# A change to a kernel

A Trainium2 kernel in Tile for eight cores. Each change is traced through the code before it is run; then its result is given, and at the end why.

## The inputs

From the reference program:

~~~python
kernel_name = 'mk_flamingo_gated_d1_seqx_r2_70709e'
~~~

The reference program's inputs, by name, type and shape, before any split over the cores:

~~~text
x: bfloat16 [2, 1024, 2048]
ctx_4096: bfloat16 [2, 2048, 2048]
g_xattn: bfloat16 [1]
g_ffn: bfloat16 [1]
L0_xattn_x1_scale: bfloat16 [1]
L0_xattn_x1_zp: bfloat16 [1]
L0_xattn_x2_scale: bfloat16 [1]
L0_xattn_x2_zp: bfloat16 [1]
L0_ffn_A: bfloat16 [4, 16, 2048]
L0_ffn_B: bfloat16 [4, 2048, 16]
L0_ffn_Wr: bfloat16 [4, 2048]
~~~

## The kernel

This version passes the check below.

~~~python
import concourse.bass as bass
import concourse.tile as tile
from concourse import mybir
from concourse.libnrt import ArmIdentity, get_dma_mask_from_physical
from concourse.masks import make_identity
BF = mybir.dt.bfloat16
F32 = mybir.dt.float32
U16 = mybir.dt.uint16
ALU = mybir.AluOpType
ACTF = mybir.ActivationFunctionType
ENG = mybir.EngineType
AX = mybir.AxisListType
NARM = 128
PA = {a.logical: a.pa for a in (ArmIdentity(k, n=NARM) for k in range(NARM))}
def mask_to(src, dst):
    return get_dma_mask_from_physical(PA[src].phys, PA[dst].phys)
def input_shard_spec():
    return {
        "x": ("core_a", None, None),
        "ctx_4096": ("core_a", None, ("core_b", "hbm")),
        "L0_ffn_B": (None, ("core_b", "hbm"), None),
    }
def kernel(tc, ins, outs):
    nc = tc.nc
    x, ctx = ins["x"], ins["ctx_4096"]
    A, Bm, Wr = ins["L0_ffn_A"], ins["L0_ffn_B"], ins["L0_ffn_Wr"]
    out = outs[0]
    D = 2048
    NT = 8
    NS = 512
    KT = 16
    groups = [list(range(8))]
    import contextlib
    with contextlib.ExitStack() as st:
        cp = st.enter_context(tc.sbuf_pool(name="const", bufs=1))
        big = st.enter_context(tc.sbuf_pool(name="big", bufs=1))
        xp = st.enter_context(tc.sbuf_pool(name="xp", bufs=2))
        qp = st.enter_context(tc.sbuf_pool(name="qp", bufs=2))
        wk = st.enter_context(tc.sbuf_pool(name="wk", bufs=2))
        sm = st.enter_context(tc.sbuf_pool(name="sm", bufs=3))
        ps_a = st.enter_context(tc.psum_pool(name="psa", bufs=2))
        ps_t = st.enter_context(tc.psum_pool(name="pst", bufs=3))
        ps_s = st.enter_context(tc.psum_pool(name="pss", bufs=1))
        pid = nc.sync.partition_id()
        j = pid % 4
        ident = cp.tile([128, 128], BF, name="ident")
        make_identity(nc, ident[:])
        sc = cp.tile([1, 8], BF, name="sc")
        nc.vector.memset(sc[:], 0.0)
        for i, k in enumerate(["L0_xattn_x1_scale", "L0_xattn_x1_zp", "L0_xattn_x2_scale", "L0_xattn_x2_zp", "g_xattn", "g_ffn"]):
            nc.scalar.dma_start(sc[0:1, i:i + 1], ins[k][:].unsqueeze(0))
        ones = cp.tile([1, 128], BF, name="ones")
        nc.vector.memset(ones[:], 1.0)
        scp = ps_s.tile([128, 512], F32, name="small")
        nc.tensor.matmul(scp[:, 0:8], ones[:], sc[:], start=True, stop=True)
        scb = cp.tile([128, 8], F32, name="scb")
        nc.vector.tensor_copy(scb[:], scp[:, 0:8])
        s1, z1, s2, z2 = (scb[:, i:i + 1] for i in range(4))
        inv = cp.tile([128, 2], F32, name="inv")
        nc.vector.reciprocal(inv[:, 0:1], s1)
        nc.vector.reciprocal(inv[:, 1:2], s2)
        th = cp.tile([128, 2], F32, name="th")
        nc.scalar.activation(th[:], scb[:, 4:6], ACTF.Tanh)
        kx = cp.tile([128, 1], F32, name="kx")
        nc.vector.tensor_scalar(kx[:], th[:, 0:1], s1, s2, ALU.mult, ALU.mult)
        kf = cp.tile([128, 1], F32, name="kf")
        nc.vector.tensor_scalar(kf[:], th[:, 1:2], 4.0, None, ALU.mult)
        eps = cp.tile([128, 1], F32, name="eps")
        nc.vector.memset(eps[:], 1e-5)
        q2 = big.tile([128, KT, NS], BF, name="q2")
        ctxv = ctx[0].rearrange("(kt p) n -> p kt n", p=128)
        for c in range(4):
            cc = xp.tile([128, 4, NS], BF, name="cc")
            nc.sync.dma_start(cc[:], ctxv[:, c * 4:(c + 1) * 4, :])
            cu = xp.tile([128, 4, NS], U16, name="cu")
            nc.vector.tensor_scalar(cu[:], cc[:], inv[:, 1:2], z2, ALU.mult, ALU.add)
            nc.vector.tensor_scalar(q2[:, c * 4:(c + 1) * 4, :], cu[:], 255.0, z2, ALU.min, ALU.subtract)
        xr = big.tile([128, NT, NS], BF, name="xr")
        nc.sync.dma_start(xr[:], x[0].rearrange("(t p) c -> p t c", p=128)[:, :, bass.ds(j * NS, NS)])
        wn = big.tile([68, D], BF, name="wn")
        nc.scalar.dma_start(wn[0:64, :], A.rearrange("e r i -> (e r) i"))
        nc.scalar.dma_start(wn[64:68, :], Wr[:, :])
        ws = big.tile([68, NS], BF, name="ws")
        nc.sync.dma_start(ws[0:64, :], A.rearrange("e r i -> (e r) i")[:, bass.ds(j * NS, NS)])
        nc.sync.dma_start(ws[64:68, :], Wr[:, bass.ds(j * NS, NS)])
        wt = cp.tile([128, 4, 68], BF, name="wt")
        for i in range(4):
            tp = ps_t.tile([128, 8, 128], BF, name="tp")
            nc.tensor.transpose(tp[:, 0, 0:68], ws[:, i * 128:(i + 1) * 128], ident[0:68, 0:68])
            nc.vector.tensor_copy(wt[:, i, :], tp[:, 0, 0:68])
        wnf = big.tile([68, 128], F32, name="wnf")
        csum = cp.tile([68, 1], F32, name="csum")
        nc.vector.reduce_sum(csum[:], wn[:], axis=AX.X)
        nc.vector.memset(wnf[:], 1.0)
        nc.vector.tensor_scalar(wnf[:], wnf[:], csum[:], None, ALU.mult)
        idf = cp.tile([128, 128], F32, name="idf")
        nc.vector.tensor_copy(idf[:], ident[:])
        csp = ps_s.tile([128, 512], F32, name="small")
        nc.tensor.matmul(csp[:, 0:68], wnf[:], idf[0:68, 0:68], start=True, stop=True)
        cs = cp.tile([128, 68], F32, name="cs")
        nc.scalar.copy(cs[:], csp[:, 0:68])
        bn = big.tile([128, 4, 4, 16], BF, name="bn")
        for e in range(4):
            nc.scalar.dma_start(bn[:, e, :, :], Bm[e].rearrange("(p o) r -> p o r", p=128))
        bt = cp.tile([64, NS], BF, name="bt")
        bnr = big.tile([128, 4, 4, 16], BF, name="bnr")
        nc.vector.tensor_copy(bnr[:].rearrange("p o e r -> p e o r"), bn[:])
        for o in range(4):
            tp = ps_t.tile([128, 8, 128], BF, name="tp")
            nc.tensor.transpose(tp[0:64, 0, :], bnr[:, o, :, :].rearrange("p e r -> p (e r)"), ident[:])
            nc.vector.tensor_copy(bt[:].rearrange("k (p o) -> k p o", o=4)[:, :, o], tp[0:64, 0, :])
        pay = [cp.tile([128, 70], F32, name=f"pay{t}") for t in range(NT)]
        rcv = [cp.tile([128, 3, 70], F32, name=f"rcv{t}") for t in range(NT)]
        gath = [big.tile([128, 8, NS], BF, name=f"gath{t}") for t in range(NT)]
        with tc.collective(replica_groups=groups, sems=2 * NT,
                           shared_outs=[r[:] for r in rcv] + [g[:] for g in gath]) as cc_:
            def send_stats(t):
                for arm in tc.SwitchCoreId([ENG.Pool], n=NARM):
                    me = arm.logical
                    grp = me - me % 4
                    for d in range(1, 4):
                        to = grp + (me % 4 + d) % 4
                        cc_.remote_dma(rcv[t][:, d - 1, :], pay[t][:], remote_sem=cc_.sems[t],
                                       pid=PA[to].pnc, routing_id=PA[to].rid, dma_engine_mask=mask_to(me, to))
                cc_.wait_inc(cc_.sems[t], 48, acquire=[rcv[t][:]])
            def send_out(t, ot):
                for arm in tc.SwitchCoreId([ENG.Pool, ENG.SP], n=NARM):
                    me = arm.logical
                    root = me - me % 8
                    cc_.remote_dma(gath[t][:, me % 8, :], ot[:], remote_sem=cc_.sems[NT + t],
                                   pid=PA[root].pnc, routing_id=PA[root].rid, dma_engine_mask=mask_to(me, root))
                    if me == root:
                        total = sum(bin(mask_to(root + r, root)).count("1") for r in range(8))
                        cc_.wait_inc(cc_.sems[NT + t], total, acquire=[gath[t][:]])
                        for b in range(2):
                            nc.sync.dma_start(out[b, t * 128:(t + 1) * 128, :], gath[t][:, b * 4:(b + 1) * 4, :].rearrange("p r c -> p (r c)"))
            for t in range(NT):
                xt = xp.tile([128, D], BF, name="xt")
                nc.sync.dma_start(xt[:], x[0, t * 128:(t + 1) * 128, :])
                stt = sm.tile([128, 4, 6], F32, name="stt")
                for i in range(4):
                    nc.vector.bn_stats(stt[:, i, :], xt[:, i * 512:(i + 1) * 512])
                mv = sm.tile([128, 2], F32, name="mv")
                nc.vector.bn_aggr(mv[:], stt[:].rearrange("p a b -> p (a b)"))
                sd = sm.tile([128, 1], F32, name="sd")
                nc.scalar.activation(sd[:], mv[:, 1:2], ACTF.Sqrt, bias=eps[:])
                rs = sm.tile([128, 1], F32, name="rs")
                nc.vector.reciprocal(rs[:], sd[:])
                qa = sm.tile([128, 1], F32, name="qa")
                nc.vector.tensor_scalar(qa[:], rs[:], inv[:, 0:1], None, ALU.mult)
                qb = sm.tile([128, 1], F32, name="qb")
                nc.vector.tensor_tensor(qb[:], mv[:, 0:1], qa[:], ALU.mult)
                nc.vector.tensor_tensor(qb[:], z1, qb[:], ALU.subtract)
                xu = xp.tile([128, D], U16, name="xu")
                nc.vector.tensor_scalar(xu[:], xt[:], qa[:], qb[:], ALU.mult, ALU.add)
                xq = xp.tile([128, D], BF, name="xq")
                nc.vector.tensor_scalar(xq[:], xu[:], 255.0, z1, ALU.min, ALU.subtract)
                q1 = qp.tile([128, KT, 128], BF, name="q1")
                for h in range(2):
                    tp = ps_t.tile([128, 8, 128], BF, name="tp")
                    for i in range(8):
                        nc.tensor.transpose(tp[:, i, :], xq[:, (h * 8 + i) * 128:(h * 8 + i + 1) * 128], ident[:])
                    nc.scalar.copy(q1[:, h * 8:(h + 1) * 8, :], tp[:])
                at = ps_a.tile([128, NS], F32, name="at")
                for k in range(KT):
                    nc.tensor.matmul(at[:], q1[:, k, :], q2[:, k, :], start=(k == 0), stop=(k == KT - 1))
                x2 = wk.tile([128, NS], F32, name="x2")
                nc.vector.scalar_tensor_tensor(x2[:], at[:], kx[:], xr[:, t, :], ALU.mult, ALU.add)
                x2b = wk.tile([128, NS], BF, name="x2b")
                nc.scalar.activation(x2b[:], x2[:], ACTF.Copy, accum_out=pay[t][:, 68:69])
                sqj = wk.tile([128, NS], BF, name="sqj")
                nc.scalar.activation(sqj[:], x2[:], ACTF.Square, accum_out=pay[t][:, 69:70])
                tp = ps_t.tile([128, 8, 128], BF, name="tp")
                for i in range(4):
                    nc.tensor.transpose(tp[:, i, :], x2b[:, i * 128:(i + 1) * 128], ident[:])
                x2t = wk.tile([128, 4, 128], BF, name="x2t")
                nc.scalar.copy(x2t[:], tp[:, 0:4, :])
                mp = ps_s.tile([128, 512], F32, name="small")
                for i in range(4):
                    nc.tensor.matmul(mp[:, 0:68], x2t[:, i, :], wt[:, i, :], start=(i == 0), stop=(i == 3))
                nc.scalar.copy(pay[t][:, 0:68], mp[:, 0:68])
                send_stats(t)
                tot = sm.tile([128, 70], F32, name="tot")
                nc.vector.reduce_sum(tot[:], rcv[t][:].rearrange("p s c -> p c s"), axis=AX.X)
                nc.vector.tensor_tensor(tot[:], tot[:], pay[t][:], ALU.add)
                mq = sm.tile([128, 2], F32, name="mq")
                nc.vector.tensor_scalar(mq[:], tot[:, 68:70], 1.0 / D, None, ALU.mult)
                nm = sm.tile([128, 2], F32, name="nm")
                nc.vector.tensor_scalar(nm[:, 0:1], mq[:, 0:1], -1.0, None, ALU.mult)
                nc.vector.scalar_tensor_tensor(nm[:, 1:2], mq[:, 0:1], nm[:, 0:1], mq[:, 1:2], ALU.mult, ALU.add)
                nc.scalar.activation(nm[:, 1:2], nm[:, 1:2], ACTF.Sqrt, bias=eps[:])
                r2 = sm.tile([128, 1], F32, name="r2")
                nc.vector.reciprocal(r2[:], nm[:, 1:2])
                y = sm.tile([128, 68], F32, name="y")
                nc.vector.scalar_tensor_tensor(y[:], cs[:], nm[:, 0:1], tot[:, 0:68], ALU.mult, ALU.add)
                l8 = sm.tile([128, 8], F32, name="l8")
                nc.vector.memset(l8[:, 4:8], -3.0e38)
                nc.vector.tensor_scalar(l8[:, 0:4], y[:, 64:68], r2[:], None, ALU.mult)
                m8 = sm.tile([128, 8], F32, name="m8")
                nc.vector.max(m8[:], l8[:])
                nm1 = sm.tile([128, 1], F32, name="nm1")
                nc.vector.tensor_scalar(nm1[:], m8[:, 0:1], -1.0, None, ALU.mult)
                ex = sm.tile([128, 4], F32, name="ex")
                nc.scalar.activation(ex[:], l8[:, 0:4], ACTF.Exp, bias=nm1[:])
                ge = sm.tile([128, 4], F32, name="ge")
                sg = sm.tile([128, 1], F32, name="sg")
                nc.vector.scalar_tensor_tensor(ge[:], l8[:, 0:4], m8[:, 1:2], ex[:], ALU.is_ge, ALU.mult, accum_out=sg[:])
                rg = sm.tile([128, 1], F32, name="rg")
                nc.vector.reciprocal(rg[:], sg[:])
                nc.vector.tensor_scalar(rg[:], rg[:], r2[:], kf[:], ALU.mult, ALU.mult)
                nc.vector.tensor_scalar(ge[:], ge[:], rg[:], None, ALU.mult)
                gm = sm.tile([128, 4, 16], BF, name="gm")
                nc.vector.tensor_tensor(gm[:], y[:, 0:64].rearrange("p (e r) -> p e r", e=4), ge[:].unsqueeze(2).to_broadcast([128, 4, 16]), ALU.mult)
                tp2 = ps_t.tile([128, 8, 128], BF, name="tp")
                nc.tensor.transpose(tp2[0:64, 0, :], gm[:].rearrange("p e r -> p (e r)"), ident[:])
                gt = sm.tile([64, 128], BF, name="gt")
                nc.scalar.copy(gt[:], tp2[0:64, 0, :])
                dl = ps_a.tile([128, NS], F32, name="dl")
                nc.tensor.matmul(dl[:], gt[:], bt[:], start=True, stop=True)
                ot = wk.tile([128, NS], BF, name="ot")
                nc.vector.tensor_tensor(ot[:], dl[:], x2[:], ALU.add)
                send_out(t, ot)
~~~

## The check

Each version is built for the chip and then run in the instruction-level simulator with its race detector on. The run must end, and the outputs must be finite and agree with the reference within bounds. A version can fail by a data race, a semaphore race, a deadlock, NaN or inf, wrong values, a read of memory that it has not written, or a refusal by the build. The simulator fills memory that was never written with NaN and refuses most reads of bytes that still belong to an earlier tile. Tile gives a tile its slot at its first write; tiles of one tag take their slots in the order in which the code first writes them, while other ready work may be reordered; a deadlock over slots is found when the kernel is built. The race detector takes semaphore waits and drains, with what follows from them, as order. Queue order serves between TensorE's matmuls and transposes, except in the row-tile case below; on another engine it does not order a compute instruction's write after an earlier compute instruction's read, whatever the distance. It also counts as data races, when nothing orders them, two engines on one PSUM bank and 32-partition quadrant, reads included; two matmuls from different row tiles of one tiling mode into one bank and quadrant; and two Pool instructions in which different Q7 cores both read or both write the same 16 partitions, the cores being counted from each operand's start partition. A wait on an engine's compute instruction covers its earlier compute instructions. Most reads of SBUF or PSUM bytes last written under another tensor's name are refused, padding included.

## Change 1, to the kernel above

~~~diff
--- before.py
+++ after.py
@@ -1,3 +1,4 @@
+import contextlib
 import concourse.bass as bass
 import concourse.tile as tile
 from concourse import mybir
@@ -12,6 +13,10 @@
 AX = mybir.AxisListType
 NARM = 128
 PA = {a.logical: a.pa for a in (ArmIdentity(k, n=NARM) for k in range(NARM))}
+D = 2048
+NT = 8
+NS = 512
+SSQ, MID, NEGM, POSM, LOG, PW = 0, 1, 65, 66, 67, 71
 def mask_to(src, dst):
     return get_dma_mask_from_physical(PA[src].phys, PA[dst].phys)
 def input_shard_spec():
@@ -25,198 +30,317 @@
     x, ctx = ins["x"], ins["ctx_4096"]
     A, Bm, Wr = ins["L0_ffn_A"], ins["L0_ffn_B"], ins["L0_ffn_Wr"]
     out = outs[0]
-    D = 2048
-    NT = 8
-    NS = 512
-    KT = 16
     groups = [list(range(8))]
-    import contextlib
     with contextlib.ExitStack() as st:
         cp = st.enter_context(tc.sbuf_pool(name="const", bufs=1))
-        big = st.enter_context(tc.sbuf_pool(name="big", bufs=1))
-        xp = st.enter_context(tc.sbuf_pool(name="xp", bufs=2))
-        qp = st.enter_context(tc.sbuf_pool(name="qp", bufs=2))
-        wk = st.enter_context(tc.sbuf_pool(name="wk", bufs=2))
-        sm = st.enter_context(tc.sbuf_pool(name="sm", bufs=3))
+        w2 = st.enter_context(tc.sbuf_pool(name="w2", bufs=2))
+        w3 = st.enter_context(tc.sbuf_pool(name="w3", bufs=3))
         ps_a = st.enter_context(tc.psum_pool(name="psa", bufs=2))
-        ps_t = st.enter_context(tc.psum_pool(name="pst", bufs=3))
-        ps_s = st.enter_context(tc.psum_pool(name="pss", bufs=1))
-        pid = nc.sync.partition_id()
-        j = pid % 4
-        ident = cp.tile([128, 128], BF, name="ident")
+        ps_d = st.enter_context(tc.psum_pool(name="psd", bufs=1))
+        ps_q = st.enter_context(tc.psum_pool(name="psq", bufs=1))
+        ps_t = st.enter_context(tc.psum_pool(name="pst", bufs=2))
+        ps_s = st.enter_context(tc.psum_pool(name="pss", bufs=2))
+        def T(name, shape, dt=F32):
+            return cp.tile(shape, dt, name=name)
+        sc = T("sc", [1, 8], BF)
+        nc.vector.memset(sc[:], 0.0)
+        for i, k in enumerate(["L0_xattn_x1_scale", "L0_xattn_x2_scale", "L0_xattn_x1_zp", "L0_xattn_x2_zp", "g_xattn", "g_ffn"]):
+            nc.gpsimd.dma_start(sc[0:1, i:i + 1], ins[k][:].unsqueeze(0))
+        xt = [T(f"xt{t}", [128, NS], BF) for t in range(2)] + [T("xtr", [128, 6, NS], BF)]
+        cc = [T(f"cc{q}", [128, 4, NS], BF) for q in range(4)]
+        xr = T("xr", [128, NT, NS], BF)
+        wn = T("wn", [68, D], BF)
+        ws = T("ws", [68, NS], BF)
+        bn = T("bn", [128, 4, 4, 16], BF)
+        own = x[0].rearrange("(t j r) (q c) -> j (r q) t c", j=4, r=32, q=4)
+        Af = A.rearrange("e r i -> (e r) i")
+        for arm in tc.SwitchCoreId([ENG.SP], n=NARM):
+            j = arm.logical % 4
+            nc.sync.dma_start(xt[0][:], own[j, :, 0, :])
+            nc.sync.dma_start(xt[1][:], own[j, :, 1, :])
+        ctxv = ctx[0].rearrange("(q i p) n -> q p i n", q=4, p=128)
+        for q in range(4):
+            nc.sync.dma_start(cc[q][:], ctxv[q])
+        for arm in tc.SwitchCoreId([ENG.SP], n=NARM):
+            j = arm.logical % 4
+            nc.sync.dma_start(xt[2][:], own[j, :, 2:8, :])
+            nc.sync.dma_start(ws[0:64, :], Af[:, j * NS:(j + 1) * NS])
+            nc.sync.dma_start(ws[64:68, :], Wr[:, j * NS:(j + 1) * NS])
+            nc.sync.dma_start(xr[:], x[0].rearrange("(t p) c -> p t c", p=128)[:, :, j * NS:(j + 1) * NS])
+        nc.sync.dma_start(wn[0:64, :], Af)
+        nc.sync.dma_start(wn[64:68, :], Wr[:, :])
+        for e in range(4):
+            nc.sync.dma_start(bn[:, e, :, :], Bm[e].rearrange("(p o) r -> p o r", p=128))
+        ident = T("ident", [128, 128], BF)
         make_identity(nc, ident[:])
-        sc = cp.tile([1, 8], BF, name="sc")
-        nc.vector.memset(sc[:], 0.0)
-        for i, k in enumerate(["L0_xattn_x1_scale", "L0_xattn_x1_zp", "L0_xattn_x2_scale", "L0_xattn_x2_zp", "g_xattn", "g_ffn"]):
-            nc.scalar.dma_start(sc[0:1, i:i + 1], ins[k][:].unsqueeze(0))
-        ones = cp.tile([1, 128], BF, name="ones")
+        mk = T("mk", [128, 128])
+        nc.gpsimd.memset(mk[:], 0.25)
+        nc.gpsimd.affine_select(out=mk[:], in_=mk[:], compare_op=ALU.is_ge, fill=0.0, base=0,
+                                pattern=[[-4, 32], [0, 4]], channel_multiplier=1)
+        nc.gpsimd.affine_select(out=mk[:], in_=mk[:], compare_op=ALU.is_ge, fill=0.0, base=3,
+                                pattern=[[4, 32], [0, 4]], channel_multiplier=-1)
+        ones = T("ones", [1, 128], BF)
         nc.vector.memset(ones[:], 1.0)
-        scp = ps_s.tile([128, 512], F32, name="small")
+        zz = T("zz", [128, NS], BF)
+        nc.vector.memset(zz[:], 0.0)
+        eps = T("eps", [128, 1])
+        nc.vector.memset(eps[:], 1e-5)
+        tots = [T(f"tot{t}", [128, PW + 4]) for t in range(NT)]
+        for t in range(NT):
+            nc.gpsimd.memset(tots[t][:, PW:PW + 4], -3.0e38)
+        wt = T("wt", [128, 4, 70], BF)
+        nc.gpsimd.memset(wt[:, :, 64:65], -1.0 / D)
+        nc.gpsimd.memset(wt[:, :, 65:66], 1.0 / D)
+        scb = T("scb", [128, 8])
+        inv = T("inv", [128, 2])
+        z1, z2 = scb[:, 2:3], scb[:, 3:4]
+        kx = T("kx", [128, 1])
+        kf = T("kf", [128, 1])
+        q2 = cc
+        bt = T("bt", [64, NS], BF)
+        q1 = [T(f"q1_{t}", [128, 4, 32, 4, 4], BF) for t in range(NT)]
+        rcv = [T(f"rcv{t}", [128, 4, PW]) for t in range(NT)]
+        gath = [T(f"gath{t}", [128, 8, NS], BF) for t in range(NT)]
+        st.enter_context(tc.manual_schedule(engines={ENG.PE, ENG.DVE, ENG.Activation, ENG.Pool, ENG.SP}))
+        cx = st.enter_context(tc.collective(replica_groups=groups, sems=3 * NT,
+                                            shared_outs=[b[:] for b in q1 + rcv + gath]))
+        def group_send(sem, src, dst):
+            for arm in tc.SwitchCoreId([ENG.Pool], n=NARM):
+                me = arm.logical
+                grp = me - me % 4
+                dsts = [bass.Dst(dst[:, me % 4], rid=PA[p].rid, pnc=PA[p].pnc, write_sem=sem.sem)
+                        for p in range(grp, grp + 4)]
+                masks = {mask_to(me, p) for p in range(grp, grp + 4)}
+                cx.remote_dma_fused([bass.RemoteDMATransfer(dma_engine_mask=min(masks, key=lambda m: bin(m).count("1")),
+                                                            src=bass.Src(src), dsts=dsts)])
+            cx.wait_inc(sem, 64, acquire=[dst[:]])
+        def root_send(t, ot):
+            sem = cx.sems[2 * NT + t]
+            for arm in tc.SwitchCoreId([ENG.Pool, ENG.SP], n=NARM):
+                me = arm.logical
+                root = me - me % 8
+                cx.remote_dma(gath[t][:, me % 8, :], ot[:], remote_sem=sem,
+                              pid=PA[root].pnc, routing_id=PA[root].rid, dma_engine_mask=mask_to(me, root))
+                if me == root:
+                    total = sum(bin(mask_to(root + r, root)).count("1") for r in range(8))
+                    cx.wait_inc(sem, total, acquire=[gath[t][:]])
+                    for b in range(2):
+                        nc.sync.dma_start(out[b, t * 128:(t + 1) * 128, :],
+                                          gath[t][:, b * 4:(b + 1) * 4, :].rearrange("p r c -> p (r c)"))
+        dum = ps_d.tile([128, NS], F32, name="dl")
+        def warm(n):
+            for _ in range(n):
+                nc.tensor.matmul(dum[:], zz[:, 0:128], zz[:], start=True, stop=True)
+        prep = {}
+        def prep_stats(ts):
+            n = len(ts)
+            u = ts[0]
+            mv = T(f"mv{u}", [128, n, 2])
+            for i, t in enumerate(ts):
+                src = xt[t][:] if t < 2 else xt[2][:, t - 2, :]
+                s6 = T(f"bs{t}", [128, 6])
+                nc.vector.bn_stats(s6[:], src)
+                nc.vector.bn_aggr(mv[:, i, :], s6[:])
+            sq = T(f"psq{u}", [128, n])
+            nc.vector.tensor_tensor(sq[:], mv[:, :, 0], mv[:, :, 0], ALU.mult)
+            nc.vector.tensor_tensor(mv[:, :, 1], mv[:, :, 1], sq[:], ALU.add)
+            pst = ps_s.tile([128, 128], F32, name="small")
+            nc.tensor.matmul(pst[:, 0:2 * n], mk[:], mv[:].rearrange("p a b -> p (a b)"), start=True, stop=True)
+            pm = pst[:, 0:2 * n].rearrange("p (a b) -> p a b", b=2)
+            m = T(f"pm{u}", [128, n])
+            nc.vector.tensor_copy(m[:], pm[:, :, 0])
+            m2 = T(f"pm2{u}", [128, n])
+            nc.vector.tensor_tensor(m2[:], m[:], m[:], ALU.mult)
+            v = T(f"pv{u}", [128, n])
+            nc.vector.tensor_tensor(v[:], pm[:, :, 1], m2[:], ALU.subtract)
+            nc.vector.tensor_scalar(v[:], v[:], 0.0, None, ALU.max)
+            lv = T(f"plv{u}", [128, n])
+            nc.scalar.activation(lv[:], v[:], ACTF.Ln, bias=eps[:])
+            rs = T(f"prs{u}", [128, n])
+            nc.scalar.activation(rs[:], lv[:], ACTF.Exp, scale=-0.5)
+            prep[u] = (m, rs)
+        def prep_quant(ts):
+            n = len(ts)
+            u = ts[0]
+            m, rs = prep[u]
+            qa = T(f"qa{u}", [128, n])
+            nc.vector.tensor_scalar(qa[:], rs[:], inv[:, 0:1], None, ALU.mult)
+            qb = T(f"qb{u}", [128, n])
+            nc.vector.tensor_tensor(qb[:], m[:], qa[:], ALU.mult)
+            nc.vector.tensor_scalar(qb[:], qb[:], -1.0, z1, ALU.mult, ALU.add)
+            for i, t in enumerate(ts):
+                prep["ab", t] = qa[:, i:i + 1], qb[:, i:i + 1]
+        def prep_send(t):
+            qa, qb = prep["ab", t]
+            src = xt[t][:] if t < 2 else xt[2][:, t - 2, :]
+            xu = w2.tile([128, NS], U16, name="xu")
+            nc.vector.tensor_scalar(xu[:], src, qa, qb, ALU.mult, ALU.add)
+            xq = w2.tile([128, NS], BF, name="xq")
+            nc.vector.tensor_scalar(xq[:], xu[:], 255.0, z1, ALU.min, ALU.subtract)
+            tp = ps_q.tile([128, 4, 128], BF, name="tq")
+            for i in range(4):
+                nc.tensor.transpose(tp[:, i, :], xq[:, i * 128:(i + 1) * 128], ident[:])
+            qu = w3.tile([128, 32, 4, 4], BF, name="qu")
+            nc.scalar.copy(qu[:].rearrange("p r i q -> p i r q"), tp[:].rearrange("p i (r q) -> p i r q", q=4))
+            group_send(cx.sems[t], qu[:], q1[t])
+        def ctx_quant(q):
+            cu = w2.tile([128, 4, NS], U16, name="cu")
+            nc.vector.tensor_scalar(cu[:], cc[q][:], inv[:, 1:2], z2, ALU.mult, ALU.add)
+            nc.vector.tensor_scalar(q2[q][:], cu[:], 255.0, z2, ALU.min, ALU.subtract)
+        acc, x2b, x2t, pays, gs = {}, {}, {}, {}, {}
+        def main(t, q):
+            if q == 0:
+                acc[t] = ps_a.tile([128, NS], F32, name="at")
+            for i in range(4):
+                nc.tensor.matmul(acc[t][:], q1[t][:].rearrange("p j r i q -> p (j r) i q")[:, :, i, q], q2[q][:, i, :],
+                                 start=(q == 0 and i == 0), stop=(q == 3 and i == 3))
+        def s1(t):
+            x2b[t] = w3.tile([128, NS], BF, name="x2b")
+            nc.vector.scalar_tensor_tensor(x2b[t][:], acc[t][:], kx[:], xr[:, t, :], ALU.mult, ALU.add)
+        def s2(t):
+            pays[t] = T(f"pay{t}", [128, PW])
+            tp = ps_t.tile([128, 4, 128], BF, name="tp")
+            for i in range(4):
+                nc.tensor.transpose(tp[:, i, :], x2b[t][:, i * 128:(i + 1) * 128], ident[:])
+            x2t[t] = w2.tile([128, 4, 128], BF, name="x2t")
+            nc.scalar.copy(x2t[t][:], tp[:])
+            sqj = w2.tile([128, NS], BF, name="sqj")
+            nc.scalar.activation(sqj[:], x2b[t][:], ACTF.Square, scale=float(D) ** -0.5, accum_out=pays[t][:, SSQ:SSQ + 1])
+        def s3(t):
+            mp = ps_s.tile([128, 128], F32, name="small")
+            for i in range(4):
+                nc.tensor.matmul(mp[:, 0:70], x2t[t][:, i, :], wt[:, i, :], start=(i == 0), stop=(i == 3))
+            nc.vector.tensor_copy(pays[t][:, 1:PW], mp[:, 0:70])
+            group_send(cx.sems[NT + t], pays[t][:], rcv[t])
+        def g1(t):
+            y = tots[t]
+            nc.vector.reduce_sum(y[:, 0:PW], rcv[t][:].rearrange("p s c -> p c s"), axis=AX.X)
+            nv = T(f"nv{t}", [128, 1])
+            nc.vector.tensor_scalar(nv[:], y[:, NEGM:NEGM + 1], y[:, POSM:POSM + 1], None, ALU.mult)
+            nc.vector.tensor_scalar(nv[:], nv[:], y[:, SSQ:SSQ + 1], 0.0, ALU.add, ALU.max)
+            lv = T(f"lv{t}", [128, 1])
+            nc.scalar.activation(lv[:], nv[:], ACTF.Ln, bias=eps[:])
+            rs = T(f"rs{t}", [128, 1])
+            nc.scalar.activation(rs[:], lv[:], ACTF.Exp, scale=-0.5)
+            m8 = T(f"m8{t}", [128, 8])
+            nc.vector.max(m8[:], y[:, LOG:LOG + 8])
+            dd = T(f"dd{t}", [128, 4])
+            nc.vector.tensor_scalar(dd[:], y[:, LOG:LOG + 4], m8[:, 0:1], None, ALU.subtract)
+            ex = T(f"ex{t}", [128, 4])
+            nc.scalar.activation(ex[:], dd[:], ACTF.Exp, scale=rs[:])
+            gs[t] = (m8, rs, ex)
+        def g2(t):
+            y = tots[t]
+            m8, rs, ex = gs[t]
+            ge = T(f"ge{t}", [128, 4])
+            sg = T(f"sg{t}", [128, 1])
+            nc.vector.scalar_tensor_tensor(ge[:], y[:, LOG:LOG + 4], m8[:, 1:2], ex[:], ALU.is_ge, ALU.mult, accum_out=sg[:])
+            gm = T(f"gm{t}", [128, 4, 16], BF)
+            nc.vector.tensor_tensor(gm[:], y[:, MID:MID + 64].rearrange("p (e r) -> p e r", e=4),
+                                    ge[:].unsqueeze(2).to_broadcast([128, 4, 16]), ALU.mult)
+            f = T(f"f{t}", [128, 1])
+            nc.vector.reciprocal(f[:], sg[:])
+            nc.vector.tensor_scalar(f[:], f[:], rs[:], kf[:], ALU.mult, ALU.mult)
+            gs[t] = (gm, f)
+        def s5(t):
+            gm, f = gs[t]
+            tp = ps_t.tile([128, 4, 128], BF, name="tp")
+            nc.tensor.transpose(tp[0:64, 0, :], gm[:].rearrange("p e r -> p (e r)"), ident[:])
+            gt = T(f"gt{t}", [64, 128], BF)
+            nc.scalar.copy(gt[:], tp[0:64, 0, :])
+            gs[t] = (gt, f)
+        def s6(t):
+            gt, f = gs[t]
+            dl = ps_d.tile([128, NS], F32, name="dl")
+            nc.tensor.matmul(dl[:], gt[:], bt[:], start=True, stop=True)
+            ot = w3.tile([128, NS], BF, name="ot")
+            nc.vector.scalar_tensor_tensor(ot[:], dl[:], f[:], x2b[t][:], ALU.mult, ALU.add)
+            root_send(t, ot)
+        warm(2)
+        scp = ps_s.tile([128, 128], F32, name="small")
         nc.tensor.matmul(scp[:, 0:8], ones[:], sc[:], start=True, stop=True)
-        scb = cp.tile([128, 8], F32, name="scb")
         nc.vector.tensor_copy(scb[:], scp[:, 0:8])
-        s1, z1, s2, z2 = (scb[:, i:i + 1] for i in range(4))
-        inv = cp.tile([128, 2], F32, name="inv")
-        nc.vector.reciprocal(inv[:, 0:1], s1)
-        nc.vector.reciprocal(inv[:, 1:2], s2)
-        th = cp.tile([128, 2], F32, name="th")
-        nc.scalar.activation(th[:], scb[:, 4:6], ACTF.Tanh)
-        kx = cp.tile([128, 1], F32, name="kx")
-        nc.vector.tensor_scalar(kx[:], th[:, 0:1], s1, s2, ALU.mult, ALU.mult)
-        kf = cp.tile([128, 1], F32, name="kf")
-        nc.vector.tensor_scalar(kf[:], th[:, 1:2], 4.0, None, ALU.mult)
-        eps = cp.tile([128, 1], F32, name="eps")
-        nc.vector.memset(eps[:], 1e-5)
-        q2 = big.tile([128, KT, NS], BF, name="q2")
-        ctxv = ctx[0].rearrange("(kt p) n -> p kt n", p=128)
-        for c in range(4):
-            cc = xp.tile([128, 4, NS], BF, name="cc")
-            nc.sync.dma_start(cc[:], ctxv[:, c * 4:(c + 1) * 4, :])
-            cu = xp.tile([128, 4, NS], U16, name="cu")
-            nc.vector.tensor_scalar(cu[:], cc[:], inv[:, 1:2], z2, ALU.mult, ALU.add)
-            nc.vector.tensor_scalar(q2[:, c * 4:(c + 1) * 4, :], cu[:], 255.0, z2, ALU.min, ALU.subtract)
-        xr = big.tile([128, NT, NS], BF, name="xr")
-        nc.sync.dma_start(xr[:], x[0].rearrange("(t p) c -> p t c", p=128)[:, :, bass.ds(j * NS, NS)])
-        wn = big.tile([68, D], BF, name="wn")
-        nc.scalar.dma_start(wn[0:64, :], A.rearrange("e r i -> (e r) i"))
-        nc.scalar.dma_start(wn[64:68, :], Wr[:, :])
-        ws = big.tile([68, NS], BF, name="ws")
-        nc.sync.dma_start(ws[0:64, :], A.rearrange("e r i -> (e r) i")[:, bass.ds(j * NS, NS)])
-        nc.sync.dma_start(ws[64:68, :], Wr[:, bass.ds(j * NS, NS)])
-        wt = cp.tile([128, 4, 68], BF, name="wt")
-        for i in range(4):
-            tp = ps_t.tile([128, 8, 128], BF, name="tp")
-            nc.tensor.transpose(tp[:, 0, 0:68], ws[:, i * 128:(i + 1) * 128], ident[0:68, 0:68])
-            nc.vector.tensor_copy(wt[:, i, :], tp[:, 0, 0:68])
-        wnf = big.tile([68, 128], F32, name="wnf")
-        csum = cp.tile([68, 1], F32, name="csum")
-        nc.vector.reduce_sum(csum[:], wn[:], axis=AX.X)
-        nc.vector.memset(wnf[:], 1.0)
-        nc.vector.tensor_scalar(wnf[:], wnf[:], csum[:], None, ALU.mult)
-        idf = cp.tile([128, 128], F32, name="idf")
-        nc.vector.tensor_copy(idf[:], ident[:])
-        csp = ps_s.tile([128, 512], F32, name="small")
-        nc.tensor.matmul(csp[:, 0:68], wnf[:], idf[0:68, 0:68], start=True, stop=True)
-        cs = cp.tile([128, 68], F32, name="cs")
-        nc.scalar.copy(cs[:], csp[:, 0:68])
-        bn = big.tile([128, 4, 4, 16], BF, name="bn")
-        for e in range(4):
-            nc.scalar.dma_start(bn[:, e, :, :], Bm[e].rearrange("(p o) r -> p o r", p=128))
-        bt = cp.tile([64, NS], BF, name="bt")
-        bnr = big.tile([128, 4, 4, 16], BF, name="bnr")
-        nc.vector.tensor_copy(bnr[:].rearrange("p o e r -> p e o r"), bn[:])
-        for o in range(4):
-            tp = ps_t.tile([128, 8, 128], BF, name="tp")
-            nc.tensor.transpose(tp[0:64, 0, :], bnr[:, o, :, :].rearrange("p e r -> p (e r)"), ident[:])
-            nc.vector.tensor_copy(bt[:].rearrange("k (p o) -> k p o", o=4)[:, :, o], tp[0:64, 0, :])
-        pay = [cp.tile([128, 70], F32, name=f"pay{t}") for t in range(NT)]
-        rcv = [cp.tile([128, 3, 70], F32, name=f"rcv{t}") for t in range(NT)]
-        gath = [big.tile([128, 8, NS], BF, name=f"gath{t}") for t in range(NT)]
-        with tc.collective(replica_groups=groups, sems=2 * NT,
-                           shared_outs=[r[:] for r in rcv] + [g[:] for g in gath]) as cc_:
-            def send_stats(t):
-                for arm in tc.SwitchCoreId([ENG.Pool], n=NARM):
-                    me = arm.logical
-                    grp = me - me % 4
-                    for d in range(1, 4):
-                        to = grp + (me % 4 + d) % 4
-                        cc_.remote_dma(rcv[t][:, d - 1, :], pay[t][:], remote_sem=cc_.sems[t],
-                                       pid=PA[to].pnc, routing_id=PA[to].rid, dma_engine_mask=mask_to(me, to))
-                cc_.wait_inc(cc_.sems[t], 48, acquire=[rcv[t][:]])
-            def send_out(t, ot):
-                for arm in tc.SwitchCoreId([ENG.Pool, ENG.SP], n=NARM):
-                    me = arm.logical
-                    root = me - me % 8
-                    cc_.remote_dma(gath[t][:, me % 8, :], ot[:], remote_sem=cc_.sems[NT + t],
-                                   pid=PA[root].pnc, routing_id=PA[root].rid, dma_engine_mask=mask_to(me, root))
-                    if me == root:
-                        total = sum(bin(mask_to(root + r, root)).count("1") for r in range(8))
-                        cc_.wait_inc(cc_.sems[NT + t], total, acquire=[gath[t][:]])
-                        for b in range(2):
-                            nc.sync.dma_start(out[b, t * 128:(t + 1) * 128, :], gath[t][:, b * 4:(b + 1) * 4, :].rearrange("p r c -> p (r c)"))
-            for t in range(NT):
-                xt = xp.tile([128, D], BF, name="xt")
-                nc.sync.dma_start(xt[:], x[0, t * 128:(t + 1) * 128, :])
-                stt = sm.tile([128, 4, 6], F32, name="stt")
-                for i in range(4):
-                    nc.vector.bn_stats(stt[:, i, :], xt[:, i * 512:(i + 1) * 512])
-                mv = sm.tile([128, 2], F32, name="mv")
-                nc.vector.bn_aggr(mv[:], stt[:].rearrange("p a b -> p (a b)"))
-                sd = sm.tile([128, 1], F32, name="sd")
-                nc.scalar.activation(sd[:], mv[:, 1:2], ACTF.Sqrt, bias=eps[:])
-                rs = sm.tile([128, 1], F32, name="rs")
-                nc.vector.reciprocal(rs[:], sd[:])
-                qa = sm.tile([128, 1], F32, name="qa")
-                nc.vector.tensor_scalar(qa[:], rs[:], inv[:, 0:1], None, ALU.mult)
-                qb = sm.tile([128, 1], F32, name="qb")
-                nc.vector.tensor_tensor(qb[:], mv[:, 0:1], qa[:], ALU.mult)
-                nc.vector.tensor_tensor(qb[:], z1, qb[:], ALU.subtract)
-                xu = xp.tile([128, D], U16, name="xu")
-                nc.vector.tensor_scalar(xu[:], xt[:], qa[:], qb[:], ALU.mult, ALU.add)
-                xq = xp.tile([128, D], BF, name="xq")
-                nc.vector.tensor_scalar(xq[:], xu[:], 255.0, z1, ALU.min, ALU.subtract)
-                q1 = qp.tile([128, KT, 128], BF, name="q1")
-                for h in range(2):
-                    tp = ps_t.tile([128, 8, 128], BF, name="tp")
-                    for i in range(8):
-                        nc.tensor.transpose(tp[:, i, :], xq[:, (h * 8 + i) * 128:(h * 8 + i + 1) * 128], ident[:])
-                    nc.scalar.copy(q1[:, h * 8:(h + 1) * 8, :], tp[:])
-                at = ps_a.tile([128, NS], F32, name="at")
-                for k in range(KT):
-                    nc.tensor.matmul(at[:], q1[:, k, :], q2[:, k, :], start=(k == 0), stop=(k == KT - 1))
-                x2 = wk.tile([128, NS], F32, name="x2")
-                nc.vector.scalar_tensor_tensor(x2[:], at[:], kx[:], xr[:, t, :], ALU.mult, ALU.add)
-                x2b = wk.tile([128, NS], BF, name="x2b")
-                nc.scalar.activation(x2b[:], x2[:], ACTF.Copy, accum_out=pay[t][:, 68:69])
-                sqj = wk.tile([128, NS], BF, name="sqj")
-                nc.scalar.activation(sqj[:], x2[:], ACTF.Square, accum_out=pay[t][:, 69:70])
-                tp = ps_t.tile([128, 8, 128], BF, name="tp")
-                for i in range(4):
-                    nc.tensor.transpose(tp[:, i, :], x2b[:, i * 128:(i + 1) * 128], ident[:])
-                x2t = wk.tile([128, 4, 128], BF, name="x2t")
-                nc.scalar.copy(x2t[:], tp[:, 0:4, :])
-                mp = ps_s.tile([128, 512], F32, name="small")
-                for i in range(4):
-                    nc.tensor.matmul(mp[:, 0:68], x2t[:, i, :], wt[:, i, :], start=(i == 0), stop=(i == 3))
-                nc.scalar.copy(pay[t][:, 0:68], mp[:, 0:68])
-                send_stats(t)
-                tot = sm.tile([128, 70], F32, name="tot")
-                nc.vector.reduce_sum(tot[:], rcv[t][:].rearrange("p s c -> p c s"), axis=AX.X)
-                nc.vector.tensor_tensor(tot[:], tot[:], pay[t][:], ALU.add)
-                mq = sm.tile([128, 2], F32, name="mq")
-                nc.vector.tensor_scalar(mq[:], tot[:, 68:70], 1.0 / D, None, ALU.mult)
-                nm = sm.tile([128, 2], F32, name="nm")
-                nc.vector.tensor_scalar(nm[:, 0:1], mq[:, 0:1], -1.0, None, ALU.mult)
-                nc.vector.scalar_tensor_tensor(nm[:, 1:2], mq[:, 0:1], nm[:, 0:1], mq[:, 1:2], ALU.mult, ALU.add)
-                nc.scalar.activation(nm[:, 1:2], nm[:, 1:2], ACTF.Sqrt, bias=eps[:])
-                r2 = sm.tile([128, 1], F32, name="r2")
-                nc.vector.reciprocal(r2[:], nm[:, 1:2])
-                y = sm.tile([128, 68], F32, name="y")
-                nc.vector.scalar_tensor_tensor(y[:], cs[:], nm[:, 0:1], tot[:, 0:68], ALU.mult, ALU.add)
-                l8 = sm.tile([128, 8], F32, name="l8")
-                nc.vector.memset(l8[:, 4:8], -3.0e38)
-                nc.vector.tensor_scalar(l8[:, 0:4], y[:, 64:68], r2[:], None, ALU.mult)
-                m8 = sm.tile([128, 8], F32, name="m8")
-                nc.vector.max(m8[:], l8[:])
-                nm1 = sm.tile([128, 1], F32, name="nm1")
-                nc.vector.tensor_scalar(nm1[:], m8[:, 0:1], -1.0, None, ALU.mult)
-                ex = sm.tile([128, 4], F32, name="ex")
-                nc.scalar.activation(ex[:], l8[:, 0:4], ACTF.Exp, bias=nm1[:])
-                ge = sm.tile([128, 4], F32, name="ge")
-                sg = sm.tile([128, 1], F32, name="sg")
-                nc.vector.scalar_tensor_tensor(ge[:], l8[:, 0:4], m8[:, 1:2], ex[:], ALU.is_ge, ALU.mult, accum_out=sg[:])
-                rg = sm.tile([128, 1], F32, name="rg")
-                nc.vector.reciprocal(rg[:], sg[:])
-                nc.vector.tensor_scalar(rg[:], rg[:], r2[:], kf[:], ALU.mult, ALU.mult)
-                nc.vector.tensor_scalar(ge[:], ge[:], rg[:], None, ALU.mult)
-                gm = sm.tile([128, 4, 16], BF, name="gm")
-                nc.vector.tensor_tensor(gm[:], y[:, 0:64].rearrange("p (e r) -> p e r", e=4), ge[:].unsqueeze(2).to_broadcast([128, 4, 16]), ALU.mult)
-                tp2 = ps_t.tile([128, 8, 128], BF, name="tp")
-                nc.tensor.transpose(tp2[0:64, 0, :], gm[:].rearrange("p e r -> p (e r)"), ident[:])
-                gt = sm.tile([64, 128], BF, name="gt")
-                nc.scalar.copy(gt[:], tp2[0:64, 0, :])
-                dl = ps_a.tile([128, NS], F32, name="dl")
-                nc.tensor.matmul(dl[:], gt[:], bt[:], start=True, stop=True)
-                ot = wk.tile([128, NS], BF, name="ot")
-                nc.vector.tensor_tensor(ot[:], dl[:], x2[:], ALU.add)
-                send_out(t, ot)
+        nc.vector.reciprocal(inv[:], scb[:, 0:2])
+        warm(3)
+        prep_stats([0])
+        ctx_quant(0)
+        prep_quant([0])
+        warm(4)
+        prep_send(0)
+        prep_stats([1])
+        ctx_quant(1)
+        prep_quant([1])
+        warm(2)
+        prep_send(1)
+        ga = T("ga", [128, 2])
+        nc.vector.scalar_tensor_tensor(ga[:], scb[:, 4:6], -1.0, scb[:, 4:6], ALU.mult, ALU.max)
+        te = T("te", [128, 2])
+        nc.scalar.activation(te[:], ga[:], ACTF.Exp, scale=-2.0)
+        tn = T("tn", [128, 2])
+        nc.vector.tensor_scalar(tn[:], te[:], -1.0, 1.0, ALU.mult, ALU.add)
+        nc.vector.tensor_scalar(te[:], te[:], 1.0, None, ALU.add)
+        nc.vector.reciprocal(te[:], te[:])
+        nc.vector.tensor_tensor(tn[:], tn[:], te[:], ALU.mult)
+        sgn = T("sgn", [128, 2])
+        nc.vector.tensor_scalar(sgn[:], scb[:, 4:6], 0.0, 2.0, ALU.is_ge, ALU.mult)
+        nc.vector.tensor_scalar(sgn[:], sgn[:], -1.0, None, ALU.add)
+        nc.vector.tensor_tensor(tn[:], tn[:], sgn[:], ALU.mult)
+        nc.vector.tensor_scalar(kx[:], tn[:, 0:1], scb[:, 0:1], scb[:, 1:2], ALU.mult, ALU.mult)
+        nc.vector.tensor_scalar(kf[:], tn[:, 1:2], 4.0, None, ALU.mult)
+        ctx_quant(2)
+        ctx_quant(3)
+        def weights():
+            csum = T("csum", [68, 1])
+            nc.scalar.activation(wn[:], wn[:], ACTF.Copy, scale=1.0 / D, accum_out=csum[:])
+            wc = T("wc", [68, NS], BF)
+            nc.vector.tensor_scalar(wc[:], ws[:], csum[:], None, ALU.subtract)
+            tp = ps_t.tile([128, 4, 128], BF, name="tp")
+            for i in range(4):
+                nc.tensor.transpose(tp[:, i, 0:68], wc[:, i * 128:(i + 1) * 128], ident[0:68, 0:68])
+            nc.vector.tensor_copy(wt[:, :, 0:64], tp[:, :, 0:64])
+            nc.vector.tensor_copy(wt[:, :, 66:70], tp[:, :, 64:68])
+        def expert_out():
+            bnr = T("bnr", [128, 4, 4, 16], BF)
+            nc.vector.tensor_copy(bnr[:].rearrange("p o e r -> p e o r"), bn[:])
+            tp = ps_t.tile([128, 4, 128], BF, name="tp")
+            for o in range(4):
+                nc.tensor.transpose(tp[0:64, o, :], bnr[:, o, :, :].rearrange("p e r -> p (e r)"), ident[:])
+            nc.scalar.copy(bt[:].rearrange("k (p o) -> k o p", o=4), tp[0:64, :, :])
+        for t in range(NT + 2):
+            a, b = t - 1, t - 2
+            live = t < NT
+            if live:
+                main(t, 0)
+            if 0 <= b:
+                g1(b)
+            if 0 <= a < NT:
+                s1(a)
+                s2(a)
+            if live:
+                main(t, 1)
+            if t == 1:
+                weights()
+            if 0 <= b:
+                g2(b)
+            if 0 <= a < NT:
+                s3(a)
+            if live:
+                main(t, 2)
+            if 0 <= b:
+                s5(b)
+            if live:
+                main(t, 3)
+            if t == 1:
+                expert_out()
+            if 0 <= b:
+                s6(b)
+            if t == 0:
+                prep_stats([2, 3])
+                prep_quant([2, 3])
+                prep_send(2)
+            if t == 1:
+                prep_send(3)
+                prep_stats([4, 5, 6, 7])
+                prep_quant([4, 5, 6, 7])
+            if 2 <= t < 6:
+                prep_send(t + 2)
~~~

### Trace

1. Hunks in order.
   - Imports and constants: `D`, `NT`, `NS` become module-level. `SSQ, MID, NEGM, POSM, LOG, PW = 0, 1, 65, 66, 67, 71` are the payload columns.
   - Pools: SBUF `const`, `w2`, `w3`. PSUM `psa` 2, `psd` 1, `psq` 1, `pst` 2, `pss` 2.
   - Loads: scalar order becomes scales, zps, gates. `xt`, `xr` and `ws` load inside `SwitchCoreId` arms; `cc`, `wn`, `bn` load outside.
   - Constants: `mk`, `zz`, `tots`, a 70-column `wt`.
   - Collective: `sems=3 * NT`, with `q1`, `rcv`, `gath` shared; manual schedule on five engines; `group_send` fused to four cores.
   - Helpers `prep_*`, `main`, `s1`, `s2`, `s3`, `s5`, `s6`, `g1`, `g2`, then a staggered loop of `NT + 2` trips.

2. Does PSUM fit? `psa` 2 (`at`), `psd` 1 (`dl`), `psq` 1 (`tq`, 1024 B), `pst` 2 (`tp`), `pss` 2 (`small`) make 8 banks, exactly the eight that the Trainium skill gives on its PSUM page.

3. Does SBUF fit? Large tiles per partition: `gath` 65536, `q1` 32768, `cc` 16384, `rcv` about 9216, `xr` 8192, `xt` 8192, `wn` 4096, `tots` about 2560, `pay` about 2304, other constants about 6500. That is near 156,000. `w2` is 2 x (1024+1024+4096+1024+1024) = 16384; `w3` is 3 x 3072 = 9216. With some kilobytes of small tiles this stays under 190,000, and about 212,992 is usable. It closes.

4. Does the token split agree with the matmul? `own = x[0].rearrange("(t j r) (q c) -> j (r q) t c", ...)`: partition 4r+q holds token t*128+j*32+r, columns q*512 to q*512+511. The merge is legal, since r steps 2048 = 4 x 512. Transposed block i gives rows q*512+i*128+c'. `qu` is [c', r, i, q], and core j's copy lands in `q1[t][:, j]`. `main` takes `"p j r i q -> p (j r) i q"`, where j steps 512 and r steps 16, so they merge over 32 rows. The right side `q2[q][:, i, :]` holds context row q*512+i*128+p. For q=3, i=3 both are rows 1920..2047. Output partition j*32+r matches `xr[:, t, :]`.

5. Are the first statistics right? The two `affine_select` calls keep 0.25 where p-4r>=0 and 3-p+4r>=0, so `mk` averages each run of four partitions. `mv` holds mean and var+mean², so the matmul gives mean and E[x²] per token on all four partitions. `v = E2 - m2`, clamped, then exp(-0.5 ln(v+eps)) equals the old reciprocal square root. `qb = -m*qa + z1` matches the old form. The only PSUM operand in the subtraction is `pm`; `m2` is SBUF, so the two-PSUM-input trap does not apply.

6. Scalar columns: `inv` is the reciprocal of columns 0:2, the scales. `z1, z2` are columns 2 and 3, and `kx` multiplies columns 0 and 1. Tanh is (1-e)/(1+e) with e=exp(-2|g|), times a sign from `is_ge`. At g=0 it gives 0. Correct.

7. Is every payload column written, and does it mean what `g1` expects? `wt` 0:64 and 66:70 come from `weights`; 64 and 65 are -1/D and 1/D. `pays[t][:, 1:PW]` takes 70 columns, so MID is 1..64, NEGM 65, POSM 66, LOG 67..70. SSQ comes from Square with scale D**-0.5. After `reduce_sum` over four slots, NEGM*POSM = -mean², and adding SSQ gives variance. `wc = ws - csum` centres the weights, which replaces the old `cs` correction. The max reads columns 67..74; 71..74 were set to -3e38. `tots` is 75 wide, so the read ends at the edge. The final scaling by `f = rs*kf/sg` was moved after the matmul, which is linear.

8. Precision: the residual is now bf16 `x2b` rather than F32 `x2`. The output was already bf16, so this adds about one rounding. The bounds are not printed, but the size is that of the output rounding itself.

9. Semaphore counts. Indices t, 8+t, 16+t stay below 24, one use each. The old wait was 48 for three peers, so a peer mask carried 16. Now `cx.wait_inc(sem, 64, ...)` expects four times 16, the self send included. Could the minimum mask have fewer bits? Peer masks have 16 by the passing count; the self mask and the fused increment rule are not printed. A self mask below 16 would starve the wait. The Trainium skill says a local DMA posts 16 and does not treat fused sends. This remains an unprinted dependence, not a shown fault.

10. Can Pool waits close a cross-core cycle? All eight cores run the same order: `q1` sends 0, 1, 2, then in trip 1 stats 0 and send 3, then in trip 2 stats 1, output 0, send 4. Each send precedes its own wait, and peers need nothing later from the waiter. The root's output wait needs only the same-numbered send elsewhere. No cycle.

11. Is each tile available under manual order? Trip 0: `main(0)` uses `q1[0]`, and `prep_send(2)` follows. Trip 1: `weights` sits before `s3(0)`, and `expert_out` before `s6(0)` of trip 2. Trip 2 sends 4; trip 5 sends 7, used by `main(7)`. `acc[t]` reuses the slot of t-2, read by `s1(t-2)` in trip t-1, before `main(t,0)`. `x2b` lives from `s1` to `s6` one trip later, two at once against 3 slots. `x2t` is written and read in one trip. `dum` is last written by `warm(2)` before `prep_send(1)`, long before the first `dl`. Trips 8 and 9 skip `main` by `live`. No slot wait runs backwards.

12. In-place work: `q2 = cc`; the second `tensor_scalar` writes `cc[q]` but reads `cu`, the result of the reader of `cc[q]`, so a wait orders it. `wn` is scaled in place by a single activation, with `csum` F32. `qu` slot reuse at send 3 follows the wait of send 0, whose 64 includes the own copy; the release of a fused source is otherwise unprinted.

13. Operand legality: Pool touches only SBUF from partition 0, so its cores split partitions alike. `expert_out` packs four even-length bf16 transposes into one bank. The lhsT stride of 16 elements lies along one partition. DVE inputs all start at partition 0. First writes of `xt` and `ws` inside arms cover the whole tiles in every arm; `ws` is two pieces, 0:64 and 64:68.

14. Weighing: no printed line yields a wrong index, an unwritten column or a cycle. The riskiest new access is the fused send into `q1[t][:, me % 4]`, closed by `cx.wait_inc(sem, 64, acquire=[dst[:]])` if each mask has 16 bits. A hang there is the leading alternative. The forecast is a pass.

Verdict before the run: it passes the check (chance of passing: 70 in 100).

### Result

The version passed the check.

## Why change 1 passed

A near version deadlocked:

~~~text
concourse.bass_interp.DeadlockException: Deadlock detected!
Tile xq_1915 (needed by I-1916, InstTensorScalarPtr from kernel.py::176) is waiting for a slot of tag 'xq' (without tag= or offset=, a tile's tag is its name) of pool 'w2' (bufs=2); all of that tag's slots are held by xq_1907, xq_1911.
If the tiles on a line above must be live at the same time, raise bufs= for their tag or give some of them another tag.
Core 0, ins I-1918, InstTensorScalarPtr from kernel.py::174 deadlocked waiting for instruction I-1916, InstTensorScalarPtr from kernel.py::176 to start in instruction I-1918
[cut]
~~~

From that version to this one:

~~~diff
--- before.py
+++ after.py
@@ -170,12 +170,12 @@
             nc.vector.tensor_scalar(qb[:], qb[:], -1.0, z1, ALU.mult, ALU.add)
             for i, t in enumerate(ts):
-                src = xt[t][:] if t < 2 else xt[2][:, t - 2, :]
-                xu = w2.tile([128, NS], U16, name="xu")
-                nc.vector.tensor_scalar(xu[:], src, qa[:, i:i + 1], qb[:, i:i + 1], ALU.mult, ALU.add)
-                xq = w2.tile([128, NS], BF, name="xq")
-                nc.vector.tensor_scalar(xq[:], xu[:], 255.0, z1, ALU.min, ALU.subtract)
-                prep["q", t] = xq
+                prep["ab", t] = qa[:, i:i + 1], qb[:, i:i + 1]
         def prep_send(t):
-            xq = prep["q", t]
+            qa, qb = prep["ab", t]
+            src = xt[t][:] if t < 2 else xt[2][:, t - 2, :]
+            xu = w2.tile([128, NS], U16, name="xu")
+            nc.vector.tensor_scalar(xu[:], src, qa, qb, ALU.mult, ALU.add)
+            xq = w2.tile([128, NS], BF, name="xq")
+            nc.vector.tensor_scalar(xq[:], xu[:], 255.0, z1, ALU.min, ALU.subtract)
             tp = ps_q.tile([128, 4, 128], BF, name="tq")
             for i in range(4):
@@ -274,5 +274,5 @@
         prep_send(1)
         ga = T("ga", [128, 2])
-        nc.vector.tensor_scalar(ga[:], scb[:, 4:6], 0.0, None, ALU.abs_max)
+        nc.vector.scalar_tensor_tensor(ga[:], scb[:, 4:6], -1.0, scb[:, 4:6], ALU.mult, ALU.max)
         te = T("te", [128, 2])
         nc.scalar.activation(te[:], ga[:], ACTF.Exp, scale=-2.0)
~~~

The change could most easily have broken on the two-slot tag `xq` of pool `w2` under a manual schedule. The near version wrote `xu` and `xq` for every entry of `ts` inside `prep_quant`, and `prep_send` only picked the tile up with `xq = prep["q", t]`. `prep_quant([4, 5, 6, 7])` therefore needed four live `xq` tiles before any of those four sends had been issued. The message shows it: `xq_1915` waits while all slots "are held by xq_1907, xq_1911". The likely pairing is tokens 6 against 4 and 5: the readers of the held tiles are transposes written in later `prep_send` calls, while the vector queue is stuck at the third write.

In this version `prep["ab", t] = qa[:, i:i + 1], qb[:, i:i + 1]` keeps only coefficients, which sit in separately named `const` tiles. `xq = w2.tile([128, NS], BF, name="xq")` is allocated in `prep_send`, and the four transposes that read it follow at once, so an older slot always has its readers already issued. The rule, from the message: a tag's simultaneously live tiles may not exceed `bufs`. The cross-core waits also close: each core issues the same sends, and `wait_inc` holds later accesses to its acquired buffers, executing nothing on Pool by default.

On a chip. No chip run of this version is shown, and a pass in the simulator leaves that open.

The trace in hindsight. The forecast was right. Step 11 decided it in outline, yet listed `acc`, `x2b`, `x2t`, `dum` and never `xq` or `xu`, the tag that deadlocked the near version; its "No slot wait runs backwards" holds, unproved there.
Step 10, "Each send precedes its own wait" as Pool order: true, but `wait_inc` executes nothing on Pool by default.
Step 12, "`qu` slot reuse at send 3 follows the wait of send 0": true only by way of `main(0)`, which reads `q1[0]` on TensorE ahead of the transposes of send 3. It does not show that `qu` is free, since `acquire=[dst[:]]` names `q1[t]` and the 64 counts arrivals on this core, not the copies out of `qu` to the peers.
Step 9 rested on unprinted masks; the passing run settles the total of 64 there. Step 8 rested on unprinted bounds, also settled.

To carry over. In a manually scheduled kernel, when a helper fills tiles for a list and another helper consumes them later, count the tiles of each tag written before the first consumer is issued against `bufs`.
